# A change to a kernel

A Trainium2 kernel in raw Bass. Each change is traced through the code before it is run; then its result is given, and at the end why.

## The inputs

The reference program's inputs, by name, type and shape:

~~~text
L0_attn_x: float32 [2, 4096, 512]
L0_attn_time_maa_x: float32 [512]
L0_attn_time_maa: float32 [4, 1, 1, 512]
L0_attn_maa_w1: float32 [128, 512]
L0_attn_maa_w2: float32 [4, 32, 512]
L0_attn_decay_w1: float32 [64, 512]
L0_attn_decay_w2: float32 [64, 512]
L0_attn_aaa_w1: float32 [16, 512]
L0_attn_aaa_w2: float32 [16, 512]
L0_attn_kkk_w1: float32 [16, 512]
L0_attn_kkk_w2: float32 [16, 512]
L0_attn_gate_w1: float32 [128, 512]
L0_attn_gate_w2: float32 [128, 512]
L0_attn_ma_w1: float32 [16, 512]
L0_attn_ma_w2: float32 [16, 512]
L0_attn_mk_w1: float32 [16, 512]
L0_attn_mk_w2: float32 [16, 512]
L0_attn_time_decay: float32 [512]
L0_attn_time_faaaa: float32 [512]
L0_attn_time_aaaaa: float32 [512]
L0_attn_time_misc_a: float32 [512]
L0_attn_time_misc_k: float32 [512]
L0_attn_Wr: float32 [512, 512]
L0_attn_Wk: float32 [512, 512]
L0_attn_Wv: float32 [512, 512]
L0_attn_Wo: float32 [512, 512]
L0_attn_ln_w: float32 [512]
L0_attn_ln_b: float32 [512]
L0_ffn_weight_q: int8 [512, 512]
L0_ffn_weight_scale: float32 [512]
L0_ffn_bias: float32 [512]
~~~

## The kernel

This version passes the check below. Parts that the changes do not touch are left out, as marked.

~~~python
from contextlib import ExitStack
import concourse.bass as bass
from concourse import mybir
F32 = mybir.dt.float32
BF16 = mybir.dt.bfloat16
I32 = mybir.dt.int32
ALU = mybir.AluOpType
ACT = mybir.ActivationFunctionType
AX = mybir.AxisListType
P = 128
HS = 32
CHUNK = 32
HALF = CHUNK // 2
TB = 64
# ... lines 15 to 24 left out
def count(i, per_tile, k):
    return i * per_tile + k
def rwkv_ffn_kernel(nc, a, out):
    B, T, C = a["x"].shape
    KB = C // P
    QH = P // HS
    NC = TB // CHUNK
    G = KB * B * NC
    GS = KB * B
    TOK = B * TB
    W = KB * TOK
    NT = T // TB
    assert TOK == P and W == 512 and C % P == 0
    with ExitStack() as ctx:
        def sb(name, shape, dt=F32):
            return ctx.enter_context(nc.sbuf_tensor(name, shape, dt))
        def sem(name):
            return ctx.enter_context(nc.semaphore(name))
# ... lines 43 to 62 left out
        mask_b = sb("mask_b", [P, 2, CHUNK])
        mask_k = sb("mask_k", [P, 2, CHUNK])
        mask_half = sb("mask_half", [P, CHUNK])
        ident_half = sb("ident_half", [P, HALF])
# ... lines 67 to 76 left out
        xn = sb("xn", [P, C])
        xT = sb("xT", [P, KB, B, TB + 1])
        xx = sb("xx", [P, KB, B, TB])
        mix = xn[:].rearrange("p (k b t) -> p k b t", k=KB, b=B)
        lo = sb("lo", [P, TOK])
        XWA, XK, XV, XRG = range(4)
        xm = [sb(f"xm_{n}", [P, KB, B, TB]) for n in ("wa", "k", "v", "rg")]
        hid = [sb("hid_wa", [P, TOK]), sb("hid_k", [P // 2, TOK]), sb("hid_g", [P, TOK])]
        z = sb("z", [P, W])
        sig = sb("sig", [P, W])
        lnsig = sb("lnsig", [P, W])
        cum = sb("cum", [P, W])
        ga, gma, gmk = sb("ga", [P, W]), sb("gma", [P, W]), sb("gmk", [P, W])
        kraw, kk, sq, rn = (sb(n, [P, W]) for n in ("kraw", "kk", "sq", "rn"))
        kmod = sb("kmod", [P, G, CHUNK])
        kept = sb("kept", [P, W])
        pdec = sb("pdec", [P, G, CHUNK + 1])
# ... lines 94 to 100 stand in the diff
        bt, kt = sb("bt", [P, G, CHUNK]), sb("kt", [P, G, CHUNK])
        spare = w_ffn_int[:].rearrange("p k n two -> p (k n two)").bitcast(F32)
        spare_used = [0]
# ... lines 104 to 110 left out
        v_sum = sb("v_sum", [P, G])
        qk = in_spare(G)
        qkT = sb("qkT", [P, G, HS])
# ... lines 114 to 120 stand in the diff
        km = spare[:, spare_used[0]:spare_used[0] + 3 * G * CHUNK].rearrange("p (j g t) -> p j g t", j=3, t=CHUNK)
        bt2, kt2 = (in_spare(2 * G).rearrange("p (g h) t -> p g h t", h=2) for _ in range(2))
        tx = sb("tx", [P, G, CHUNK])
        rhs_sb = sb("rhs_sb", [P, GS, HS])
        u2 = sb("u2", [P, GS, 2, HS])
# ... lines 126 to 129 left out
        ysq = sq
        gn_var = sb("gn_var", [P, G])
        gn_rstd = rn
# ... lines 133 to 139 left out
        fb = [ctx.enter_context(nc.psum_tensor(f"bank{n}", [P, 512], F32)) for n in range(4)]
        bank_a, bank_b = (ctx.enter_context(nc.psum_tensor(f"bank_{n}", [P, 1024], F32)) for n in "ab")
        MIX_BANK = (1, 3, 2, 0)
# ... lines 143 to 146 left out
        (p_xT, p_lo, p_xm, p_hid, p_hg, p_z, p_gates, p_k, p_v, p_r) = (
            sem(f"p_{n}") for n in "xT lo xm hid hg z gates k v r".split())
        (v_st1, v_shift1, v_xx, v_mix, v_xm, v_w, v_cum, v_kk, v_sqT, v_kss, v_ss, v_rn, v_kkn, v_a, v_b,
         v_wm, v_k, v_q) = (
# ... lines 151 to 159 stand in the diff
        (v_vraw, v_vsum, v_vT, v_qkT, v_rk, v_blT, v_klT, v_pm, v_km, v_e, v_ptT, v_sums, v_te, v_t4, v_tx,
         v_teT, v_t, v_rhs, v_state, v_rkv) = (
            sem(f"v_{n}") for n in
            "vraw vsum vT qkT rk blT klT pm km e ptT sums te t4 tx teT t rhs state rkv".split())
        a_pw, a_u, a_y, a_g, a_b2, a_k2, a_vT2 = (sem(f"a_{n}") for n in "pw u y g b2 k2 vT2".split())
        g_qk, g_qkf, g_rkv, g_aqs = (sem(f"g_{n}") for n in "qk qkf rkv aqs".split())
        keys_moved, queries_moved = (sem(f"{n}_moved") for n in ("keys", "queries"))
        p_o, p_qT, p_ffn = (sem(f"p_{n}") for n in "o qT ffn".split())
        (v_ysqT, v_yvar, v_yrs, v_z1, v_yg, v_x2, v_st2, v_x2n, v_qs, v_q1, v_q2, v_ffn) = (
            sem(f"v_{n}") for n in "ysqT yvar yrs z1 yg x2 st2 x2n qs q1 q2 ffn".split())
        a_ysq, a_lnv, a_rstd, a_affine, a_qT = (sem(f"a_{n}") for n in "ysq lnv rstd affine qT".split())
        g_z3, g_rs2, g_x2b, g_out = (sem(f"g_{n}") for n in "z3 rs2 x2b out".split())
# ... lines 172 to 215 left out
        def quad(h):
            return slice(HS * h, HS * h + HS)
        def two_heads(h):
            return slice(2 * HS * h, 2 * HS * h + 2 * HS)
# ... lines 220 to 229 stand in the diff
            def load_x(i):
                sp.wait_ge(a_xn, count(i, 1, 0))
# ... lines 232 to 257 left out
            def move_queries(m):
                sp.wait_ge(g_aqs, count(m, 1, 1))
                sp.wait_ge(p_rhs, count(m, NC, 0))
                for pair in range(2):
                    sp.dma_start(streamed[P // 2:, :, pair], aq_state[two_heads(pair)]).then_inc(queries_moved, 16)
            def move_keys(m):
                sp.wait_ge(v_km, count(m, 1, 1))
                sp.wait_ge(v_klT, count(m, 1, 1))
                sp.wait_ge(p_rhs, count(m, NC, 0))
# ... lines 267 to 287 left out
            sp.wait_ge(stored, 32 * NT)
        @block.gpsimd
        def _(pool):
# ... lines 291 to 298 left out
            def constants():
# ... lines 300 to 323 left out
                pool.memset(xT[:, :, :, 0:1], 0.0).then_inc(const_done, 1)
            def masks():
                then(pool.memset(ident32[:], 0.0))
                for t in (mask_b, mask_k, mask_half):
                    then(pool.memset(t[:], 1.0))
                for h in range(QH):
                    q = quad(h)
# ... lines 331 to 333 left out
                    keep(mask_b[q, 0, :], -1, -1, 1)
                    keep(mask_b[q, 0, HALF:], -HALF, 1, 0)
                    keep(mask_b[q, 1, :], 0, -1, 1)
                    keep(mask_half[q, 0:HALF], HALF - 1, -1, 0)
                    keep(mask_half[q, HALF:], -HALF, 1, 0)
                nc.gpsimd.tensor_tensor(ident_half[:], ident32[:, 0:HALF], ident32[:, HALF:],
# ... lines 340 to 346 stand in the diff
                return t[:].rearrange("p (g t) -> p g t", t=CHUNK)
            def mul(out_, in0, in1):
                return nc.gpsimd.tensor_tensor(out_, in0, in1, ALU.mult)
            def add(out_, in0, in1):
                return nc.gpsimd.tensor_tensor(out_, in0, in1, ALU.add)
# ... lines 352 to 354 left out
            def mixed_inputs(i, first, last):
                for n in range(first, last + 1):
                    pool.wait_ge(v_xm, count(i, 4, n + 1))
                    add(xm[n][:], xm[n][:], xT[:, :, :, 1:]).then_inc(g_xm, 1)
# ... lines 359 to 363 left out
            def undecayed(i):
                pool.wait_ge(a_pinv, count(i, 1, 1))
                mul(kmod[:], by_chunk(kraw), pinv[:, :, 1:]).then_inc(g_kp, 1)
                pool.wait_ge(v_kkn, count(i, 1, 1))
                mul(kkp[:], by_chunk(kk), pinv[:, :, 1:]).then_inc(g_kkp, 1)
                pool.wait_ge(g_kp, count(i, 1, 1))
                pool.wait_ge(a_ew, count(i, 1, 1))
                mul(kmod[:], kmod[:], by_chunk(z)).then_inc(g_kz, 1)
            def bonus(m):
                pool.wait_ge(v_q, count(m, 1, 1))
                pool.wait_ge(v_k, count(m, 1, 1))
                mul(qk, aq[:, 1], kt[:]).then_inc(g_qk, 1)
            def weighted_bonus(m):
                pool.wait_ge(v_qkT, count(m, 1, 1))
                by_block = qkT[:].rearrange("p (k n) t -> p k n t", k=KB)
                mul(by_block, by_block, faaaa_T[:].unsqueeze(2).to_broadcast([P, KB, B * NC, HS])).then_inc(g_qkf, 1)
            def bonus_values(m):
                pool.wait_ge(v_rk, count(m, 1, 1))
                mul(qkT[:], vT_raw, rk[:].unsqueeze(2).to_broadcast([P, G, HS])).then_inc(g_rkv, 1)
            def state_queries(m):
                pool.wait_ge(v_q, count(m, 1, 1))
# ... lines 385 to 387 left out
                mul(aq_state[:, 2], ident32[:].unsqueeze(1).to_broadcast([P, G, HS]),
                    whole.to_broadcast([P, G, HS])).then_inc(g_aqs, 1)
            def add_bonus(n):
                pool.wait_ge(a_affine, count(n, 1, 1))
                add(yc[:], yc[:], rkv[:]).then_inc(g_z3, 1)
# ... lines 393 to 395 left out
            def residual_bias(n):
                pool.wait_ge(v_x2, count(n, 1, 1))
                add(x2b[:], xres[:], ffn_bias[:]).then_inc(g_x2b, 1)
            def finish_rows(n):
                pool.wait_ge(g_x2b, count(n, 1, 1))
                pool.wait_ge(v_ffn, count(n, 1, 1))
                add(o_sb[:], o_sb[:], x2b[:]).then_inc(g_out, 1)
# ... lines 403 to 441 left out
        def _(act):
            def run(out_, in_, func, **kw):
                return nc.scalar.activation(out_, in_, func, **kw)
            def normalised(i):
                act.wait_ge(v_shift1, count(i, 1, 1))
                act.wait_ge(p_lo, count(i, 1, 0))
                run(xn[:], xin[:], ACT.Identity, scale=rs1[:, 1:2], bias=shift1[:]).then_inc(a_xn, 1)
            def front_transposed(i):
                act.wait_ge(g_xm, count(i, 4, 0))
                act.wait_ge(v_mix, count(i, 1, 0))
                run(xT[:, :, :, 0:1], xT[:, :, :, TB:TB + 1], ACT.Copy).then_inc(a_carry, 1)
                act.wait_ge(a_carry, count(i, 1, 1))
                act.wait_ge(p_xT, count(i, 1, 1))
                run(xT[:, :, :, 1:], fb[3][:].rearrange("p (k b t) -> p k b t", k=KB, b=B),
                    ACT.Copy).then_inc(a_xT, 1)
            def low_rank(i):
                act.wait_ge(p_lo, count(i, 1, 1))
                run(lo[:], fb[3][:, 0:TOK], ACT.Tanh).then_inc(a_lo, 1)
            def hidden(i, n):
                act.wait_ge(p_hid, count(i, 2, n + 1))
                if n == 0:
                    run(hid[0][0:LIN, :], fb[3][0:LIN, 0:TOK], ACT.Tanh)
                    run(hid[0][LIN:, :], fb[3][LIN:, 0:TOK], ACT.Identity, bias=one_wa[LIN:, :]).then_inc(a_hid, 1)
                else:
                    run(hid[1][0:HS, :], fb[2][0:HS, 0:TOK], ACT.Tanh)
                    run(hid[1][HS:, :], fb[2][HS:LIN, 0:TOK], ACT.Identity, bias=one_k[HS:LIN, :]).then_inc(a_hid, 1)
            def gate_hidden(i):
                act.wait_ge(p_hg, count(i, 1, 1))
                act.wait_ge(p_g, count(i, 1, 0))
                run(hid[2][:], fb[1][:, 0:TOK], ACT.Tanh).then_inc(a_hg, 1)
            def keys(i):
                act.wait_ge(p_k, count(i, 1, 1))
                act.wait_ge(g_kp, count(i, 1, 0))
                run(kraw[:], fb[0][:], ACT.Copy, scale=-1.0).then_inc(a_k, 1)
            def decay_gate(i):
                act.wait_ge(p_z, count(i, 1, 1))
                run(z[:], fb[0][:], ACT.Copy).then_inc(a_z, 1)
                run(sig[:], fb[0][:], ACT.Sigmoid).then_inc(a_sig, 1)
            def squares(i):
# ... lines 481 to 484 left out
                run(sq[:], kk[:], ACT.Square).then_inc(a_sq, 1)
            def a_gate(i):
                act.wait_ge(p_gates, count(i, 1, 1))
                act.wait_ge(v_b, count(i, 1, 0))
                run(ga[:], fb[0][:], ACT.Sigmoid, scale=-1.0).then_inc(a_a, 1)
            def ma_gate(i):
                act.wait_ge(p_gates, count(i, 1, 1))
                run(gma[:], fb[2][:], ACT.Sigmoid, scale=-1.0).then_inc(a_ma, 1)
            def mk_gate(i):
                act.wait_ge(p_gates, count(i, 1, 1))
                run(gmk[:], fb[3][:], ACT.Sigmoid).then_inc(a_mk, 1)
            def log_sigmoid(i):
                act.wait_ge(a_sig, count(i, 1, 1))
                act.wait_ge(v_w, count(i, 1, 0))
                run(lnsig[:], sig[:], ACT.Ln, bias=sig_floor[:]).then_inc(a_lnsig, 1)
            def log_squares(i):
                act.wait_ge(v_ss, count(i, 1, 1))
                run(kss[:], kss[:], ACT.Ln, scale=SS_SCALE).then_inc(a_lnss, 1)
            def exponentials(i):
                act.wait_ge(a_lnss, count(i, 1, 1))
                run(kss[:], kss[:], ACT.Exp, scale=-0.5, bias=ss_shift[:]).then_inc(a_rn, 1)
# ... lines 506 to 508 left out
                run(pinv[:, :, 0:CHUNK], cum_c, ACT.Exp, scale=DECAY_SCALE).then_inc(a_pinv, 1)
                run(pdec[:, :, 0:CHUNK], cum_c, ACT.Exp, scale=-DECAY_SCALE).then_inc(a_p, 1)
# ... lines 511 to 520 stand in the diff
                run(val[:], fb[1][:], ACT.Copy).then_inc(a_v, 1)
            def power(m, k):
                act.wait_ge(p_pw, count(m, POWERS, k + 1))
                run(pw[:, :, 0, :], pairs(bank_a)[:, :, 0, :], ACT.Copy).then_inc(a_pw, 1)
            def by_parity(out_, in_):
                run(out_[:, :, 0, :], in_, ACT.Identity, scale=parity[:, 0:1])
# ... lines 527 to 533 stand in the diff
                act.wait_ge(keys_moved, count(m, 32, 0))
                by_parity(bt2, bt[:]).then_inc(a_b2, 1)
            def key_pairs(m):
                act.wait_ge(v_k, count(m, 1, 1))
                act.wait_ge(p_sk, count(m, 1, 0))
                by_parity(kt2, kt[:]).then_inc(a_k2, 1)
            def value_pairs(m):
                act.wait_ge(v_vT, count(m, 1, 1))
                act.wait_ge(p_rhs, count(m, NC, 0))
                for pair in range(2):
                    for h in range(2):
                        ins = run(stacked[:P // 2, pair, :, h, :], vT[two_heads(pair)], ACT.Identity,
                                  scale=parity[two_heads(pair), h:h + 1])
                ins.then_inc(a_vT2, 1)
            def outputs(m, c):
# ... lines 549 to 555 stand in the diff
                run(gate[:], fb[2][:], ACT.Copy).then_inc(a_g, 1)
            def squared_heads(n):
                act.wait_ge(a_y, count(n, NC, NC))
                act.wait_ge(v_ysqT, count(n, 1, 0))
                act.wait_ge(v_sqT, min(count(n + 1, 1, 1), NT))
                run(ysq[:], y_sb[:], ACT.Square).then_inc(a_ysq, 1)
            def exp_tables():
                nc.scalar.preload_act_table_set("natural_log_exp_and_others")
            def log_variance(n):
                act.wait_ge(v_yvar, count(n, 1, 1))
                run(gn_var[:], gn_var[:], ACT.Ln, scale=1.0 / HS, bias=gn_eps[:]).then_inc(a_lnv, 1)
            def inverse_deviation(n):
                act.wait_ge(a_lnv, count(n, 1, 1))
                run(gn_var[:], gn_var[:], ACT.Exp, scale=-0.5).then_inc(a_rstd, 1)
            def head_affine(n):
                act.wait_ge(v_z1, count(n, 1, 1))
                for k in range(KB):
                    c = slice(k * TOK, (k + 1) * TOK)
                    ins = run(yc[:, c], yc[:, c], ACT.Identity, scale=ln_w[:, k:k + 1], bias=ln_b[:, k:k + 1])
                ins.then_inc(a_affine, 1)
            def quantised(n):
                act.wait_ge(p_qT, count(n, 1, 1))
                run(qT[:], fb[1][:].bitcast(BF16)[:, 0:W].rearrange("p (k t) -> p k t", k=KB),
# ... lines 579 to 584 stand in the diff
                if project:
                    keys(i)
                if finish:
# ... lines 588 to 595 left out
                if finish:
# ... lines 597 to 616 left out
                if project:
                    log_squares(i)
                    exp_tables()
                    key_decay(i)
# ... lines 621 to 635 stand in the diff
                    hidden(j, 0)
# ... lines 637 to 643 stand in the diff
            act.wait_ge(ffn_done, 1)
            tile_step(1, finish=False)
            for i in range(2, NT - 1):
                tile_step(i)
            tile_step(NT - 1, mix=False)
            tile_step(NT, mix=False, project=False)
            tile_step(NT + 1, mix=False, project=False, solve=False)
        @block.vector
        def _(dve):
            V = nc.vector
            def tt(out_, in0, in1, op):
                return V.tensor_tensor(out_, in0, in1, op)
            def by_chunk(t):
                return t[:].rearrange("p (g t) -> p g t", t=CHUNK)
            def norm_input(i):
# ... lines 659 to 664 left out
                V.tensor_scalar(rs1[:, 0:1], mv1[:, 1:2], LN_EPS, None, ALU.add).then_inc(v_st1, 1)
            def norm_shift(i):
                dve.wait_ge(g_rs1, count(i, 1, 1))
                dve.wait_ge(a_xn, count(i, 1, 0))
                V.scalar_tensor_tensor(shift1[:], mv1[:, 0:1], -1.0, rs1[:, 1:2], ALU.mult,
                                       ALU.mult).then_inc(v_shift1, 1)
            def shift_mix(i):
                dve.wait_ge(a_xT, count(i, 1, 1))
                tt(xx[:], xT[:, :, :, 0:TB], xT[:, :, :, 1:], ALU.subtract).then_inc(v_xx, 1)
# ... lines 674 to 678 left out
            def mixed_inputs(i, first, last):
                for n in range(first, last + 1):
                    dve.wait_ge(p_xm, count(i, 1, 1))
                    g = (1, 2, 3, 0)[n]
                    bank = fb[MIX_BANK[n]]
# ... lines 684 to 688 left out
            def removal_keys(i):
                dve.wait_ge(p_gates, count(i, 1, 1))
                dve.wait_ge(a_k, count(i, 1, 1))
                tt(kk[:], fb[1][:], kraw[:], ALU.subtract).then_inc(v_kk, 1)
            def decay_sums(i):
                dve.wait_ge(a_sig, count(i, 1, 1))
                V.tensor_tensor_scan(cum[:, ::-1], chunk_reset[:], sig[:, ::-1], 0.0, ALU.mult,
                                     ALU.add).then_inc(v_cum, 1)
            def key_norm(i):
                dve.wait_ge(a_sq, count(i, 1, 1))
                V.transpose(by_chunk(rn), by_chunk(sq)).then_inc(v_sqT, 1)
                dve.wait_ge(v_sqT, count(i, 1, 1))
                V.tensor_reduce(kss[:], by_chunk(rn), AX.X, ALU.add).then_inc(v_kss, 1)
                dve.wait_ge(v_kss, count(i, 1, 1))
                V.tensor_scalar(kss[:], kss[:], KK_FLOOR, None, ALU.max).then_inc(v_ss, 1)
            def key_decay(i):
                dve.wait_ge(a_lnsig, count(i, 1, 1))
                tt(z[:], z[:], lnsig[:], ALU.min).then_inc(v_w, 1)
                dve.wait_ge(v_w, count(i, 1, 1))
                dve.wait_ge(a_mk, count(i, 1, 1))
                V.scalar_tensor_tensor(z[:], z[:], -0.5, gmk[:], ALU.add, ALU.mult).then_inc(v_wm, 1)
            def removal_directions(i):
                dve.wait_ge(a_rn, count(i, 1, 1))
                V.transpose(by_chunk(rn), kss[:].unsqueeze(2).to_broadcast([P, G, CHUNK])).then_inc(v_rn, 1)
                dve.wait_ge(v_rn, count(i, 1, 1))
                tt(kk[:], kk[:], rn[:], ALU.mult).then_inc(v_kkn, 1)
            def undecayed(i):
                dve.wait_ge(a_a, count(i, 1, 1))
                dve.wait_ge(g_kkp, count(i, 1, 1))
                V.scalar_tensor_tensor(bt[:], by_chunk(ga), -1.0, kkp[:], ALU.add, ALU.mult).then_inc(v_b, 1)
# ... lines 719 to 721 left out
                V.scalar_tensor_tensor(kt[:], by_chunk(kept), -1.0, kmod[:], ALU.add, ALU.mult).then_inc(v_k, 1)
            def decayed(i):
                dve.wait_ge(v_kkn, count(i, 1, 1))
                dve.wait_ge(a_p, count(i, 1, 1))
                dve.wait_ge(p_sk, count(i, 1, 0))
# ... lines 727 to 734 stand in the diff
                dve.wait_ge(v_vraw, count(m, 1, 1))
                V.tensor_reduce(v_sum[:], vT_raw, AX.X, ALU.add).then_inc(v_vsum, 1)
                dve.wait_ge(v_vsum, count(m, 1, 1))
                dve.wait_ge(a_vT2, count(m, 1, 0))
                V.scalar_tensor_tensor(vT[:], v_sum[:].unsqueeze(2).to_broadcast([P, G, HS]), -1.0 / HS, vT_raw,
                                       ALU.mult, ALU.add).then_inc(v_vT, 1)
            def token_major_keys(m):
                dve.wait_ge(v_k, count(m, 1, 1))
# ... lines 743 to 757 stand in the diff
                tt(km[:, 0:2].rearrange("p j g t -> p g j t"), pairs(bank_b), mask_k[:].unsqueeze(1).to_broadcast([P, G, 2, CHUNK]),
                   ALU.mult).then_inc(v_km, 1)
            def power(m, k):
# ... lines 761 to 768 stand in the diff
                   pw[:, :, 1, 0:HALF], ALU.add).then_inc(v_te, 1)
                tt(pw[:, :, 1, HALF:], bank_a[:, 0:G * CHUNK].rearrange("p (g t) -> p g t", t=CHUNK)[:, :, HALF:],
                   pw[:, :, 1, HALF:], ALU.add).then_inc(v_t4, 1)
# ... lines 772 to 777 stand in the diff
                   ALU.mult).then_inc(v_tx, 1)
            def inverse(m):
                dve.wait_ge(p_t, count(m, 1, 1))
                dve.wait_ge(v_tx, count(m, 1, 1))
                tt(tx[:, :, HALF:], bank_a[:, 0:G * HALF].rearrange("p (g t) -> p g t", t=HALF), tx[:, :, HALF:],
# ... lines 783 to 794 stand in the diff
                V.tensor_reduce(rk[:], qkT[:], AX.X, ALU.add).then_inc(v_rk, 1)
            def bonus_rows(m):
                dve.wait_ge(g_qk, count(m, 1, 1))
                V.transpose(qkT[:], qk).then_inc(v_qkT, 1)
            def bonus(m):
                dve.wait_ge(g_rkv, count(m, 1, 1))
                dve.wait_ge(g_z3, count(m, 1, 0))
                V.transpose(by_chunk(rkv), qkT[:]).then_inc(v_rkv, 1)
            def head_variance(n):
                dve.wait_ge(a_ysq, count(n, 1, 1))
                V.transpose(by_chunk(gn_rstd), by_chunk(ysq)).then_inc(v_ysqT, 1)
                dve.wait_ge(v_ysqT, count(n, 1, 1))
                V.tensor_reduce(gn_var[:], by_chunk(gn_rstd), AX.X, ALU.add).then_inc(v_yvar, 1)
            def head_norm(n):
                dve.wait_ge(a_rstd, count(n, 1, 1))
                V.transpose(by_chunk(gn_rstd), gn_var[:].unsqueeze(2).to_broadcast([P, G, CHUNK])).then_inc(v_yrs, 1)
                dve.wait_ge(v_yrs, count(n, 1, 1))
                tt(yc[:], y_sb[:], gn_rstd[:], ALU.mult).then_inc(v_z1, 1)
            def gate_heads(n):
                dve.wait_ge(g_z3, count(n, 1, 1))
                dve.wait_ge(a_g, count(n, 1, 1))
                tt(yc[:], yc[:], gate[:], ALU.mult).then_inc(v_yg, 1)
            def residual(n):
                dve.wait_ge(p_o, count(n, 1, 1))
                dve.wait_ge(res_loaded, count(n, 32, 32))
                tt(xres[:], fb[0][:], xres[:], ALU.add).then_inc(v_x2, 1)
# ... lines 821 to 826 left out
                V.tensor_scalar(rs2[:, 0:1], mv2[:, 1:2], LN_EPS, None, ALU.add).then_inc(v_st2, 1)
            def quantiser(n):
                dve.wait_ge(g_rs2, count(n, 1, 1))
                V.tensor_scalar(x2n[:], xres[:], mv2[:, 0:1], rs2[:, 1:2], ALU.subtract, ALU.mult).then_inc(v_x2n, 1)
# ... lines 831 to 833 left out
                V.tensor_scalar(qs[:, 1:2], qs[:, 0:1], Q_EPS, 1.0 / 127.0, ALU.max, ALU.mult).then_inc(v_qs, 1)
                dve.wait_ge(v_qs, count(n, 3, 2))
                V.reciprocal(qs[:, 2:3], qs[:, 1:2]).then_inc(v_qs, 1)
            def quantised_rows(n):
                dve.wait_ge(v_qs, count(n, 3, 3))
                V.tensor_scalar(x2n[:], x2n[:], qs[:, 2:3], ROUND, ALU.mult, ALU.add).then_inc(v_q1, 1)
                dve.wait_ge(v_q1, count(n, 1, 1))
                V.tensor_scalar(q_bf[:], x2n[:], ROUND, 127.0, ALU.subtract, ALU.min).then_inc(v_q2, 1)
            def feed_forward(n):
                dve.wait_ge(p_ffn, count(n, 1, 1))
                V.scalar_tensor_tensor(o_sb[:], fb[1][:], qs[:, 1:2], ffn_scale[:], ALU.mult,
                                       ALU.mult).then_inc(v_ffn, 1)
            def tile_step(i, mix=True, project=True, solve=True, finish=True):
# ... lines 847 to 852 stand in the diff
                    head_variance(n)
                if project:
# ... lines 855 to 864 left out
                if finish:
# ... lines 866 to 869 left out
                if finish:
# ... lines 871 to 880 left out
                if solve:
                    half_inverse(m)
# ... lines 883 to 888 stand in the diff
                if finish:
                    residual(n)
                if solve:
# ... lines 892 to 899 stand in the diff
                    mixed_inputs(j, XWA, XWA)
                    mixed_inputs(j, XK, XV)
                if solve:
                    bonus(m)
                if mix:
# ... lines 905 to 914 stand in the diff
            dve.wait_ge(mix_loaded, MIX_LOADED)
            tile_step(-1, project=False, solve=False, finish=False)
            tile_step(0, solve=False, finish=False)
# ... lines 918 to 921 left out
            V.transpose(faaaa_T[:], faaaa[:].unsqueeze(2).to_broadcast([P, KB, HS])).then_inc(ffn_done, 1)
            dve.wait_ge(masks_done, 1)
            tile_step(1, finish=False)
            for i in range(2, NT - 1):
                tile_step(i)
            tile_step(NT - 1, mix=False)
# ... lines 928 to 930 left out
        def _(pe):
# ... lines 932 to 950 left out
            def step_pairs(c):
                return head_pairs([(j, j * NC + c) for j in range(GS)])
            def both(t):
                return t.rearrange("p h t -> p (h t)")
            def transposed_input(i):
                pe.wait_ge(a_xn, count(i, 1, 1))
                pe.wait_ge(a_mk, count(i, 1, 0))
                for k in range(KB):
                    ins = nc.tensor.transpose(fb[3][:, k * TOK:(k + 1) * TOK], xn[:, k * P:(k + 1) * P], ident[:])
                ins.then_inc(p_xT, 1)
            def low_rank(i):
                pe.wait_ge(v_mix, count(i, 1, 1))
                full(fb[3], w_maa1, mix, [0]).then_inc(p_lo, 1)
# ... lines 964 to 970 stand in the diff
                if i >= 3:
                    pe.wait_ge(v_x2, count(i - 3, 1, 1))
                for o in range(KB):
                    for n in (XWA, XK, XV, XRG):
                        g = quad((1, 2, 3, 0)[n])
                        ins = mm(fb[MIX_BANK[n]][:, o * TOK:(o + 1) * TOK], w_maa2[g, o * P:(o + 1) * P], lo[g, :],
                                 start=True, stop=True)
                ins.then_inc(p_xm, 1)
            def hidden(i, n):
# ... lines 980 to 982 left out
                full(fb[(3, 2)[n]], w, x, [0]).then_inc(p_hid, 1)
# ... lines 984 to 990 left out
            def gates(i):
# ... lines 992 to 996 left out
                for o in range(KB):
                    for n in (AAA, MA, KKK, MK):
                        bank = fb[(0, 2, 1, 3)[n]]
# ... lines 1000 to 1004 left out
            def decay_gate(i):
                pe.wait_ge(a_a, count(i, 1, 1))
                second(fb[0], w_dec2, hid[0], range(KB)).then_inc(p_z, 1)
            def queries(i, blocks):
                if blocks[0] == 0:
                    pe.wait_ge(g_xm, count(i, 4, XRG + 1))
                    pe.wait_ge(a_ma, count(i, 1, 1))
                ins = full(fb[2], w_r, xm[XRG], blocks)
                if blocks[-1] == KB - 1:
                    ins.then_inc(p_r, 1)
            def gate_hidden(i):
                pe.wait_ge(a_v, count(i, 1, 1))
                full(fb[1], w_gate1, xm[XRG], [0]).then_inc(p_hg, 1)
            def values(i, blocks):
                if blocks[0] == 0:
                    pe.wait_ge(g_xm, count(i, 4, XV + 1))
                    pe.wait_ge(v_kk, count(i, 1, 1))
                ins = full(fb[1], w_v, xm[XV], blocks)
                if blocks[-1] == KB - 1:
# ... lines 1024 to 1030 stand in the diff
                    ins = mm(bank[q, 64 * n:64 * n + 64], both(keys_[q, g]),
                             aq[q, :, g], start=True, stop=True)
                return ins
# ... lines 1034 to 1043 stand in the diff
                    pe.wait_ge(v_e, count(m, 1, 1))
# ... lines 1045 to 1054 stand in the diff
                pe.wait_ge(v_ptT, count(m, POWERS + 1, POWERS + 1))
                for n, g, q in ALL:
                    ins = mm(bank_a[q, CHUNK * n:CHUNK * (n + 1)], pt[q, g, :], pw[q, g, 1, :], start=True, stop=True)
                ins.then_inc(p_t4, 1)
            def inverse(m):
                pe.wait_ge(v_teT, count(m, 1, 1))
                pe.wait_ge(v_t4, count(m, 1, 1))
                for n, g, q in ALL:
# ... lines 1063 to 1075 stand in the diff
                    for pair in range(2):
                        ins = mm(bank[two_heads(pair), 4 * CHUNK * j:4 * CHUNK * j + 3 * CHUNK],
                                 both(stacked[:, pair, g]), streamed[:, :, pair, g],
# ... lines 1079 to 1085 stand in the diff
                    ins = mm(bank[q, 4 * CHUNK * j + 3 * CHUNK:4 * CHUNK * (j + 1)], tx[q, g, :], rhs_sb[q, j, :],
# ... lines 1087 to 1099 stand in the diff
                if blocks[0] == 0:
                    pe.wait_ge(v_yg, count(n, 1, 1))
                    pe.wait_ge(a_sig, min(count(n + 2, 1, 1), NT))
                for k in blocks:
                    ins = mm(fb[0][:], yc[:, k * TOK:(k + 1) * TOK], w_o[:, k, :], start=(k == 0), stop=(k == KB - 1))
                if blocks[-1] == KB - 1:
                    ins.then_inc(p_o, 1)
            def quantised(n):
                pe.wait_ge(v_q2, count(n, 1, 1))
                pe.wait_ge(v_xm, min(count(n + 3, 4, XWA + 1), 4 * NT))
                pe.wait_ge(a_hg, min(count(n + 2, 1, 1), NT))
                for k in range(KB):
                    ins = nc.tensor.transpose(fb[1][:].bitcast(BF16)[:, k * TOK:(k + 1) * TOK],
                                              q_bf[:, k * P:(k + 1) * P], ident_bf[:])
                ins.then_inc(p_qT, 1)
            def feed_forward(n):
                pe.wait_ge(a_qT, count(n, 1, 1))
                for k in range(KB):
                    ins = mm(fb[1][:], qT[:, k, :], w_ffn[:, k, :], start=(k == 0), stop=(k == KB - 1))
# ... lines 1119 to 1127 stand in the diff
                if project:
                    gates(i)
                if solve:
                    power(m, 0)
                if project:
                    queries(i, [0])
# ... lines 1134 to 1137 left out
                if project:
                    queries(i, [1])
# ... lines 1140 to 1154 left out
                if finish:
# ... lines 1156 to 1161 left out
                if finish:
                    project_out(n, [3])
                if solve:
                    solve_step(m, 0)
                if project:
                    gate_hidden(i)
# ... lines 1168 to 1182 stand in the diff
                if finish:
                    feed_forward(n)
            pe.wait_ge(const_done, 1)
            pe.wait_ge(mix_loaded, MIX_LOADED)
            tile_step(-1, project=False, solve=False, finish=False)
            pe.wait_ge(project_loaded, PROJECT_LOADED)
            tile_step(0, solve=False, finish=False)
            pe.wait_ge(loaded, LOADED)
            pe.wait_ge(ffn_done, 1)
            tile_step(1, finish=False)
            for i in range(2, NT - 1):
                tile_step(i)
            tile_step(NT - 1, mix=False)
# ... lines 1196 to 1229 left out
~~~

## The check

Each version is built for the chip and then run in the instruction-level simulator with its race detector on. The run must end, and the outputs must be finite and agree with the reference within bounds. A version can fail by a data race, a semaphore race, a deadlock, NaN or inf, wrong values, a read of memory that it has not written, or a refusal by the build. The simulator fills memory that was never written with NaN and refuses most reads of bytes that still belong to an earlier tile. The race detector takes semaphore waits and drains, with what follows from them, as order. Queue order serves between TensorE's matmuls and transposes, except in the row-tile case below; on another engine it does not order a compute instruction's write after an earlier compute instruction's read, whatever the distance. It also counts as data races, when nothing orders them, two engines on one PSUM bank and 32-partition quadrant, reads included; two matmuls from different row tiles of one tiling mode into one bank and quadrant; and two Pool instructions in which different Q7 cores both read or both write the same 16 partitions, the cores being counted from each operand's start partition. A wait on an engine's compute instruction covers its earlier compute instructions. Most reads of SBUF or PSUM bytes last written under another tensor's name are refused, padding included.

## Change 1, to the kernel above

~~~diff
--- before.py
+++ after.py
@@ -94,7 +94,6 @@
         pinv = sb("pinv", [P, G, CHUNK + 1])
         kkp = sb("kkp", [P, G, CHUNK])
         kss = sb("kss", [P, G])
-        r_raw = sb("r_raw", [P, G, CHUNK])
         val = sb("val", [P, W])
         aq = sb("aq", [P, 2, G, CHUNK])
         aq_state = sb("aq_state", [P, 3, G, CHUNK])
@@ -114,7 +113,7 @@
         rk = sb("rk", [P, G])
         stacked = sb("stacked", [P, 2, G, 2, HS])
         streamed = sb("streamed", [P, 3, 2, G, CHUNK])
-        first = sb("first", [P, G, 4, CHUNK])
+        first = sb("first", [P, 6, G, CHUNK])
         pw = sb("pw", [P, G, 2, CHUNK])
         pt = in_spare(G)
         te = in_spare(G)
@@ -151,9 +150,9 @@
             sem(f"v_{n}") for n in
             "st1 shift1 xx mix xm w cum kk sqT kss ss rn kkn a b wm k q".split())
         (a_xn, a_carry, a_xT, a_lo, a_hid, a_hg, a_z, a_sig, a_a, a_ma, a_mk, a_k, a_sq, a_lnsig, a_p, a_pinv,
-         a_lnss, a_rn, a_ew, a_v, a_r) = (
+         a_lnss, a_rn, a_ew, a_v) = (
             sem(f"a_{n}") for n in
-            "xn carry xT lo hid hg z sig a ma mk k sq lnsig p pinv lnss rn ew v r".split())
+            "xn carry xT lo hid hg z sig a ma mk k sq lnsig p pinv lnss rn ew v".split())
         g_rs1, g_xm, g_keep, g_kp, g_kz, g_kkp = (sem(f"g_{n}") for n in "rs1 xm keep kp kz kkp".split())
         (p_sb, p_sk, p_pw, p_t4, p_t, p_rhs, p_u, p_s, p_g) = (
             sem(f"p_{n}") for n in "sb sk pw t4 t rhs u s g".split())
@@ -220,10 +219,8 @@
         def pairs(bank):
             return bank[:].rearrange("p (g j t) -> p g j t", j=2, t=CHUNK)
         RHS, OUT, NEW, SOL = range(4)
-        def step_bank(c):
-            return (bank_b, bank_a)[c]
-        def step_part(c, part):
-            return step_bank(c)[:].rearrange("p (g j t) -> p g j t", j=4, t=CHUNK)[:, :, part, :]
+        def step_part(part):
+            return bank_b[:].rearrange("p (g j t) -> p g j t", j=4, t=CHUNK)[:, :, part, :]
         POWERS = 3
         @block.sync
         def _(sp):
@@ -340,7 +337,7 @@
                                         ALU.add).then_inc(pool_const, 1)
                 steps[0] += 1
                 pool.wait_ge(pool_const, steps[0])
-                nc.gpsimd.tensor_tensor(first[:, :, 1, HALF:], ident_half[:].unsqueeze(1).to_broadcast([P, G, HALF]),
+                nc.gpsimd.tensor_tensor(first[:, 1, :, HALF:], ident_half[:].unsqueeze(1).to_broadcast([P, G, HALF]),
                                         ident_half[:].unsqueeze(1).to_broadcast([P, G, HALF]),
                                         ALU.mult).then_inc(masks_done, 1)
             def by_chunk(t):
@@ -511,10 +508,6 @@
             def key_decay(i):
                 act.wait_ge(v_wm, count(i, 1, 1))
                 run(z[:], z[:], ACT.Exp).then_inc(a_ew, 1)
-            def queries(i):
-                act.wait_ge(p_r, count(i, 1, 1))
-                act.wait_ge(v_q, count(i, 1, 0))
-                run(r_raw[:], fb[2][:].rearrange("p (g t) -> p g t", t=CHUNK), ACT.Copy).then_inc(a_r, 1)
             def values(i):
                 act.wait_ge(p_v, count(i, 1, 1))
                 act.wait_ge(v_vraw, count(i, 1, 0))
@@ -527,7 +520,7 @@
                 return run(out_[:, :, 1, :], in_, ACT.Identity, scale=parity[:, 1:2])
             def solution(m, c):
                 act.wait_ge(p_u, count(m, NC, c + 1))
-                by_parity(u2, step_part(c, SOL)).then_inc(a_u, 1)
+                by_parity(u2, step_part(SOL)).then_inc(a_u, 1)
             def removal_pairs(m):
                 act.wait_ge(v_b, count(m, 1, 1))
                 act.wait_ge(p_sb, count(m, 1, 0))
@@ -549,7 +542,7 @@
                 act.wait_ge(v_state, count(m, NC, c + 2))
                 act.wait_ge(v_z1, count(m, 1, 0))
                 run(y_sb[:].rearrange("p (g c t) -> p g c t", c=NC, t=CHUNK)[:, :, c, :],
-                    step_part(c, OUT), ACT.Copy).then_inc(a_y, 1)
+                    step_part(OUT), ACT.Copy).then_inc(a_y, 1)
             def output_gate(m):
                 act.wait_ge(p_g, count(m, 1, 1))
                 act.wait_ge(v_yg, count(m, 1, 0))
@@ -579,6 +572,9 @@
                     ACT.Copy).then_inc(a_qT, 1)
             def tile_step(i, mix=True, project=True, solve=True, finish=True):
                 j, m, n = i + 1, i - 1, i - 2
+                if finish:
+                    solution(n, 1)
+                    outputs(n, 1)
                 if solve:
                     removal_pairs(m)
                     key_pairs(m)
@@ -621,15 +617,11 @@
                     exponentials(i)
                 if mix:
                     low_rank(j)
-                if project:
-                    queries(i)
                 if solve:
                     solution(m, 0)
                     output_gate(m)
                 if project:
                     gate_hidden(i)
-                if solve:
-                    solution(m, 1)
                 if finish:
                     quantised(n)
                 if mix:
@@ -637,7 +629,6 @@
                     hidden(j, 1)
                 if solve:
                     outputs(m, 0)
-                    outputs(m, 1)
             act.wait_ge(const_done, 1)
             tile_step(-1, project=False, solve=False, finish=False)
             tile_step(0, solve=False, finish=False)
@@ -727,8 +718,8 @@
                 dve.wait_ge(g_aqs, count(i, 1, 0))
                 dve.wait_ge(g_qk, count(i, 1, 0))
                 tt(aq[:, 0], by_chunk(kk), pdec[:, :, 0:CHUNK], ALU.mult).then_inc(v_a, 1)
-                dve.wait_ge(a_r, count(i, 1, 1))
-                tt(aq[:, 1], r_raw[:], pdec[:, :, 1:], ALU.mult).then_inc(v_q, 1)
+                dve.wait_ge(p_r, count(i, 1, 1))
+                tt(aq[:, 1], by_chunk(fb[2]), pdec[:, :, 1:], ALU.mult).then_inc(v_q, 1)
             def token_major_values(m):
                 dve.wait_ge(a_v, count(m, 1, 1))
                 V.transpose(vT_raw, by_chunk(val)).then_inc(v_vraw, 1)
@@ -743,15 +734,16 @@
                 dve.wait_ge(p_sk, count(m, 1, 1))
                 dve.wait_ge(keys_moved, count(m, 32, 0))
                 V.transpose(km[:, 2], kt[:]).then_inc(v_klT, 1)
-                V.transpose(first[:, :, 3, :], bt[:]).then_inc(v_blT, 1)
+                V.transpose(first[:, 3 + 2 * (m % 2)], bt[:]).then_inc(v_blT, 1)
             def scores_b(m):
                 dve.wait_ge(p_sb, count(m, 1, 1))
-                tt(first[:, :, 0:3:2, :], pairs(bank_a), mask_b[:].unsqueeze(1).to_broadcast([P, G, 2, CHUNK]),
+                own = 2 + 2 * (m % 2)
+                tt(first[:, 0:own + 1:own].rearrange("p j g t -> p g j t"), pairs(bank_a), mask_b[:].unsqueeze(1).to_broadcast([P, G, 2, CHUNK]),
                    ALU.mult).then_inc(v_pm, 1)
-                tt(first[:, :, 1, 0:HALF], pairs(bank_a)[:, :, 0, HALF:],
+                tt(first[:, 1, :, 0:HALF], pairs(bank_a)[:, :, 0, HALF:],
                    mask_half[:, 0:HALF].unsqueeze(1).to_broadcast([P, G, HALF]), ALU.mult).then_inc(v_e, 1)
                 dve.wait_ge(v_pm, count(m, 1, 1))
-                V.transpose(pt, first[:, :, 0, :]).then_inc(v_ptT, 1)
+                V.transpose(pt, first[:, 0]).then_inc(v_ptT, 1)
             def scores_k(m):
                 dve.wait_ge(p_sk, count(m, 1, 1))
                 dve.wait_ge(keys_moved, count(m, 32, 0))
@@ -761,8 +753,8 @@
                 dve.wait_ge(p_pw, count(m, POWERS, k + 1))
                 dve.wait_ge(a_pw, count(m, POWERS, k + 1))
                 V.transpose(pt, pairs(bank_a)[:, :, 0, :]).then_inc(v_ptT, 1)
-                before = first if k == 0 else pw
-                tt(pw[:, :, 1, :], pairs(bank_a)[:, :, 1, :], before[:, :, 1, :], ALU.add).then_inc(v_sums, 1)
+                before = first[:, 1] if k == 0 else pw[:, :, 1, :]
+                tt(pw[:, :, 1, :], pairs(bank_a)[:, :, 1, :], before, ALU.add).then_inc(v_sums, 1)
             def half_inverse(m):
                 dve.wait_ge(p_t4, count(m, 1, 1))
                 tt(te[:, :, HALF:], bank_a[:, 0:G * CHUNK].rearrange("p (g t) -> p g t", t=CHUNK)[:, :, 0:HALF],
@@ -772,6 +764,7 @@
                 dve.wait_ge(v_te, count(m, 1, 1))
                 V.transpose(pt, te).then_inc(v_teT, 1)
                 dve.wait_ge(v_t4, count(m, 1, 1))
+                dve.wait_ge(p_u, count(m, NC, 0))
                 tt(tx[:].rearrange("p g (a t) -> p g a t", a=2),
                    pw[:, :, 1, HALF:].unsqueeze(2).to_broadcast([P, G, 2, HALF]),
                    mask_half[:].rearrange("p (a t) -> p a t", a=2).unsqueeze(1).to_broadcast([P, G, 2, HALF]),
@@ -783,12 +776,12 @@
                    ALU.add).then_inc(v_t, 1)
             def right_hand_sides(m, c):
                 dve.wait_ge(p_rhs, count(m, NC, c + 1))
-                V.transpose(rhs_sb[:], step_part(c, RHS)).then_inc(v_rhs, 1)
+                V.transpose(rhs_sb[:], step_part(RHS)).then_inc(v_rhs, 1)
             def update_state(m, c):
                 dve.wait_ge(p_s, count(m, NC, c + 1))
                 for h in range(QH):
                     to = stacked[quad(2 + h % 2), h // 2, :, h % 2, :].rearrange("p (g c) t -> p g c t", c=NC)
-                    ins = V.transpose(to[:, :, 1 - c, :], step_part(c, NEW)[quad(h)])
+                    ins = V.transpose(to[:, :, 1 - c, :], step_part(NEW)[quad(h)])
                 ins.then_inc(v_state, 1)
             def bonus_sums(m):
                 dve.wait_ge(g_qkf, count(m, 1, 1))
@@ -847,6 +840,9 @@
                 j, m, n = i + 1, i - 1, i - 2
                 if mix:
                     norm_input(j)
+                if finish:
+                    right_hand_sides(n, 1)
+                    update_state(n, 1)
                 if solve:
                     scores_b(m)
                 if finish:
@@ -883,6 +879,7 @@
                     inverse(m)
                 if project:
                     removal_directions(i)
+                    decayed(i)
                 if solve:
                     right_hand_sides(m, 0)
                     bonus_sums(m)
@@ -892,8 +889,6 @@
                     update_state(m, 0)
                 if finish:
                     quantiser(n)
-                if solve:
-                    right_hand_sides(m, 1)
                 if finish:
                     quantised_rows(n)
                 if mix:
@@ -905,10 +900,6 @@
                     mixed_inputs(j, XRG, XRG)
                 if project:
                     undecayed(i)
-                if solve:
-                    update_state(m, 1)
-                if project:
-                    decayed(i)
                 if finish:
                     feed_forward(n)
             dve.wait_ge(const_done, 1)
@@ -964,7 +955,7 @@
             def mixed_inputs(i):
                 pe.wait_ge(a_lo, count(i, 1, 1))
                 pe.wait_ge(a_hg, count(i, 1, 0))
-                pe.wait_ge(a_r, count(i, 1, 0))
+                pe.wait_ge(v_q, count(i, 1, 0))
                 pe.wait_ge(a_sig, count(i, 1, 0))
                 if i >= 2:
                     pe.wait_ge(a_g, count(i - 2, 1, 1))
@@ -1024,7 +1015,7 @@
                     ins.then_inc(p_v, 1)
             def output_gate(m):
                 pe.wait_ge(a_hg, count(m, 1, 1))
-                pe.wait_ge(a_r, min(count(m + 1, 1, 1), NT))
+                pe.wait_ge(v_q, min(count(m + 1, 1, 1), NT))
                 second(fb[2], w_gate2, hid[2], range(KB)).then_inc(p_g, 1)
             def scores(bank, keys_):
                 for n, g, q in head_pairs([(g, g) for g in range(G)]):
@@ -1034,10 +1025,11 @@
             def scores_b(m):
                 pe.wait_ge(v_q, count(m, 1, 1))
                 pe.wait_ge(a_b2, count(m, 1, 1))
-                pe.wait_ge(a_y, count(m, NC, 0))
+                pe.wait_ge(v_t, count(m, 1, 0))
                 scores(bank_a, bt2).then_inc(p_sb, 1)
             def scores_k(m):
                 pe.wait_ge(a_k2, count(m, 1, 1))
+                pe.wait_ge(a_y, count(m, NC, 0))
                 scores(bank_b, kt2).then_inc(p_sk, 1)
             def power(m, k):
                 if k == 0:
@@ -1045,10 +1037,9 @@
                 else:
                     pe.wait_ge(v_sums, count(m, POWERS, k))
                 pe.wait_ge(v_ptT, count(m, POWERS + 1, k + 1))
-                source = first if k == 0 else pw
                 for n, g, q in ALL:
                     ins = mm(bank_a[q, 64 * n:64 * n + 64], pt[q, g, :],
-                             source[q, g, 0:2].rearrange("p j t -> p (j t)"), start=True, stop=True)
+                             first[q, 0:2, g] if k == 0 else both(pw[q, g]), start=True, stop=True)
                 ins.then_inc(p_pw, 1)
             def half_inverse(m):
                 pe.wait_ge(v_sums, count(m, POWERS, POWERS))
@@ -1063,13 +1054,13 @@
                     ins = mm(bank_a[q, HALF * n:HALF * (n + 1)], pt[q, g, :], pw[q, g, 1, HALF:], start=True, stop=True)
                 ins.then_inc(p_t, 1)
             def from_values_and_state(m, c):
-                bank = step_bank(c)
+                bank = bank_b
                 if c == 0:
                     pe.wait_ge(a_vT2, count(m, 1, 1))
                     pe.wait_ge(keys_moved, count(m, 32, 32))
                     pe.wait_ge(queries_moved, count(m, 32, 32))
                 if c == 1:
-                    pe.wait_ge(v_t, count(m, 1, 1))
+                    pe.wait_ge(a_y, count(m, NC, 1))
                 pe.wait_ge(v_state, count(m, NC, c + 1))
                 for j in range(GS):
                     g = j * NC + c
@@ -1079,7 +1070,7 @@
                                  start=(j % 4 == 0), stop=False, skip_group_check=True)
                 ins.then_inc(p_rhs, 1)
             def solve_step(m, c):
-                bank = step_bank(c)
+                bank = bank_b
                 pe.wait_ge(v_t, count(m, 1, 1))
                 pe.wait_ge(v_rhs, count(m, NC, c + 1))
                 for j, g, q in step_systems(c):
@@ -1087,13 +1078,14 @@
                              start=False, stop=True, skip_group_check=True)
                 ins.then_inc(p_u, 1)
             def from_solutions(m, c):
-                bank = step_bank(c)
+                bank = bank_b
+                own = 2 + 2 * (m % 2)
                 if c == 0:
                     pe.wait_ge(v_blT, count(m, 1, 1))
                 pe.wait_ge(a_u, count(m, NC, c + 1))
                 for j, g, q in step_pairs(c):
                     ins = mm(bank[q, 4 * CHUNK * j + CHUNK:4 * CHUNK * j + 3 * CHUNK], both(u2[q, j]),
-                             first[q, g, 2:4].rearrange("p j t -> p (j t)"), start=False, stop=True,
+                             first[q, own:own + 2, g], start=False, stop=True,
                              skip_group_check=True)
                 ins.then_inc(p_s, 1)
             def project_out(n, blocks):
@@ -1119,9 +1111,16 @@
                 ins.then_inc(p_ffn, 1)
             def tile_step(i, mix=True, project=True, solve=True, finish=True):
                 j, m, n = i + 1, i - 1, i - 2
+                if finish:
+                    from_values_and_state(n, 1)
                 if project:
                     keys(i, [0, 1])
+                if finish:
+                    solve_step(n, 1)
+                if project:
                     keys(i, [2, 3])
+                if finish:
+                    from_solutions(n, 1)
                 if solve:
                     scores_b(m)
                     scores_k(m)
@@ -1168,15 +1167,10 @@
                 if solve:
                     from_solutions(m, 0)
                     output_gate(m)
-                    from_values_and_state(m, 1)
                 if mix:
                     mixed_inputs(j)
-                if solve:
-                    solve_step(m, 1)
                 if finish:
                     quantised(n)
-                if solve:
-                    from_solutions(m, 1)
                 if mix:
                     hidden(j, 0)
                     hidden(j, 1)
~~~

### Trace

1. Hunks, in order.
- `r_raw` goes; `first` becomes `[P, 6, G, CHUNK]` (was 4 planes per g).
- `a_r` goes.
- `step_part(part)` always views `bank_b`; `step_bank` goes.
- Pool's identity half goes to `first[:, 1, :, HALF:]`.
- ACT `queries` goes; `solution` and `outputs` read `bank_b`; for c=1 they move to the start of the next step, with index n.
- DVE `decayed` reads `fb[2]` after `p_r`, and moves between `removal_directions(i)` and `right_hand_sides(m, 0)`.
- `first` planes: 0 = P, 1 = E, pair 2,3 or 4,5 by `m % 2`.
- `half_inverse` gains `p_u >= 2m`.
- DVE chunk-1 RHS and state update move to the next step.
- PE: waits on `a_r` become waits on `v_q`; `scores_b` waits `v_t`; `scores_k` waits `a_y`; chunk 1 is interleaved with `keys(i)`.

2. Planes of `first`. For even m, `own` = 2 and `0:3:2` gives planes 0,2; for odd m, `own` = 4 and `0:5:4` gives 0,4. The rearrange gives [P,16,2,32], matching `pairs(bank_a)`. `bt` goes to 3 or 5. `from_solutions` reads `own:own + 2`, hence 2,3 or 4,5, as [64,2,32] against 64 output columns. `power` with k=0 reads `first[q, 0:2, g]`, P then E, as before. `scores` already gives a matmul a moving operand of that form, `aq[q, :, g]`. Every plane has a writer before its reader; plane 1 is Pool's upper half plus the `v_e` half.

3. Is a pair overwritten while chunk 1 of the previous tile still needs it? In step 2, n=0 reads planes 2,3 and m=1 writes 4,5. In step 3, m=2 writes 2,3; its DVE write waits `p_sb` for m=2, a PE instruction behind `from_solutions(0, 1)`. `token_major_keys` waits `p_sk`, later still. Planes 0 and 1 were last read by PE `power(n, 0)` and by DVE `power` and transposes; `p_sb` follows PE's wait on `v_t`, which covers those DVE reads too.

4. `bank_a` now holds scores, powers and inverses. Its last read in tile n is the add ending in `v_t`. `scores_b(m)` waits `v_t >= m`, tiles 0..m-1. ACT's bank reads precede via DVE's `a_pw` wait. No step part is left there.

5. `bank_b`, a middle trip with m=4, n=3 (step 5). `from_values_and_state(3, 1)` waits `a_y >= 7`, which is `outputs(3, 0)`; that one waits `v_state >= 8`, the initial increment plus seven updates, update(3,0) being the seventh. RHS was read before `p_u`, SOL by ACT before its OUT copy. Chunk 1 then runs p_rhs, v_rhs, p_u, a_u, p_s, v_state = 9, a_y = 8. `scores_k(4)` waits `a_y >= 8`. `from_values_and_state(4, 0)` waits `keys_moved`, and `move_keys` waits `v_km`, the read of the scores. Each pair of engines is apart on this bank. `start=(j % 4 == 0)` falls on the first matmul per bank and row pair, so has_written bits from chunk 0 are cleared.

6. Buffers that now live longer. `tx` is read by `solve_step(n, 1)`; the first write of m's `tx` waits `p_u >= 2m`, exactly that instruction. `rhs_sb`: `right_hand_sides(n, 1)` waits a `p_rhs` issued after `solve_step(n, 0)`; `right_hand_sides(m, 0)` waits one after `solve_step(n, 1)`. `u2`: `solution` waits `p_u`, behind the previous `from_solutions` on PE. `stacked` values: `value_pairs(m)` waits `p_rhs >= 2m`. `streamed`: both moves carry the same wait. State rows: update(n,1) waits `p_s`, after all earlier reads.

7. `y_sb`: `outputs(m, 0)` at the end of step i waits `v_z1 >= m`, so `head_norm(n)` has read tile n. `squared_heads(n)` waits `a_y >= 2n + 2`, and chunk 1 precedes it on ACT. `head_norm` waits `a_rstd`, whose chain contains the squares.

8. `fb[2]` read by DVE. The operation has one PSUM input and an SBUF input and writes SBUF; legal. Next writers: `output_gate(m)` waits `v_q >= min(i + 1, NT)`, `mixed_inputs(j)` waits `v_q >= j = i + 1`. The earlier `ma_gate` read is behind `a_ma` in PE `queries`. At i=0, `mixed_inputs(1)` needs `v_q` = 1, from `decayed(0)`. At step NT the min gives NT.

9. `v_q(i)` now comes before `undecayed(i)` on DVE. Did someone use it to cover `undecayed`? `gma` and `gmk` are overwritten after `p_gates`; PE passes `scores_k`, whose `a_k2` wait rests on `v_k`, before `gates`. `kmod`: Pool waits `a_pinv`, and ACT passed `key_pairs` with `v_k` first. `bonus` on Pool waits `v_k` itself. `bt`: the rewrite waits `g_kkp`, behind `v_kkn(i)`, behind the DVE transpose of the old `bt`. `kk`: DVE itself waits `g_kkp`, Pool's read, in `undecayed(i)` before the rewrite; for the read in `decayed(i)`, the rewrite waits `p_gates`, behind PE's `v_q` wait. `aq` is protected by `p_sk`, `g_aqs` and `g_qk` at count i. All covered.

10. Could the early `decayed(i)` deadlock? It waits `p_r(i)`, `a_p(i)`, `g_aqs`, `g_qk`. PE issues `p_r` before `solve_step(m, 0)`: no `queries` call stands between that and `from_solutions(m, 0)`, and the old ACT `queries(i)` preceded `solution(m, 0)`, which `from_solutions` needs. `solve_step` is PE's first wait on `v_rhs(m, 0)`. `g_qk` was needed by `bonus_rows`, necessarily ahead of `bonus_sums`, and none of the printed calls from `half_inverse` on is it. `a_p` comes just after `a_rn`, already needed by `removal_directions`. `g_aqs` is needed for `p_rhs(m, 0)` anyway. No cycle.

11. Chunk-1 cycle at step start: PE needs `a_y(n, 0)`, the last ACT call of the previous step, then `keys(i)`, whose inputs belong to that step; ACT waits `p_u`, DVE waits `p_rhs` and `p_s`. `keys` needs nothing that ACT or DVE does later in the step, as far as printed; its own waits are left out. The tail: `tile_step(NT + 1)` has finish on, so chunk 1 of NT-1 runs. The first finish is i=2, n=0.

12. Space: `first` +4096 bytes, `r_raw` -2048, net +2048 per partition. The total cannot be formed from printed lines; whether an omitted line uses `a_r` is not shown either.

13. Weighing: no fault found. The riskiest new access is `from_solutions(n, 1)` beside tile m's writes to `first`, closed by the parity planes and `p_sb`; next is the rewrite of `tx`, closed by `dve.wait_ge(p_u, count(m, NC, 0))`. The remaining risk is SBUF space or a left-out wait. The forecast is a pass.

Verdict before the run: it passes the check (chance of passing: 85 in 100).

### Result

The version passed the check.

## Why change 1 passed

A near version deadlocked:

~~~text
DeadlockException: Deadlock detected!
simulate(): machine quiescent with 25 timeline(s) still parked — deadlock:
  core 0 I-10940: parked on SemWait { wait: SyncWait { sync_type: semaphore, id: 113, ant_name: Some("p_xm"), wait_mode: sem_ge_imm, wait_value: Some(2), wait_reg: None }, receive_overhead_ns: 7 }
  core 0 I-1536: parked on SemWait { wait: SyncWait { sync_type: semaphore, id: 125, ant_name: Some("v_xm"), wait_mode: sem_ge_imm, wait_value: Some(5), wait_reg: None }, receive_overhead_ns: 35 }
[cut]
~~~

From that version to this one:

~~~diff
--- before.py
+++ after.py
@@ -880,4 +880,5 @@
                 if project:
                     removal_directions(i)
+                    decayed(i)
                 if solve:
                     right_hand_sides(m, 0)
@@ -900,6 +901,4 @@
                 if project:
                     undecayed(i)
-                if project:
-                    decayed(i)
                 if finish:
                     feed_forward(n)
~~~

The easiest place to break is the position of `decayed(i)` on DVE. With `r_raw` gone, its `tt(aq[:, 1], by_chunk(fb[2]), ...)` is the last reader of the query bank. PE `mixed_inputs(j)` now waits `pe.wait_ge(v_q, count(i, 1, 0))`, which for j is `v_q >= j`, the increment of `decayed(j - 1)`. DVE's own `mixed_inputs(j, XWA, XWA)` waits `p_xm`, which PE gives only after that wait. So `decayed(i)` must come before it on the DVE queue; the added line after `removal_directions(i)` puts it there.

The near version issues it after `undecayed(i)`. Its message fits j = 1: DVE's wait is `p_xm >= 2`, which is `count(1, 1, 1)`, and Pool's is `v_xm >= 5`, which is `count(1, 4, 1)`. PE likely sat at `v_q >= 1`; that entry is cut. DVE cannot reach `decayed(0)`, so nothing moves.

The rule comes from the code and the message: an engine's queue runs its waits in program order. In the earlier kernel a late `decayed(i)` was harmless because PE waited `a_r`, given by ACT's copy, whose own waits were for `p_r(i)` and, from DVE, the previous tile's `v_q`, not this tile's. With the early place, `p_r(i)` and `a_p(i)` do not depend on anything later in DVE's step, as far as printed.

On a chip. No chip run of this version is shown, and a pass in the simulator leaves that open.

The trace in hindsight. The forecast was right. Step 8 met the deciding wait ("At i=0, `mixed_inputs(1)` needs `v_q` = 1, from `decayed(0)`"), and step 10 showed that the early place has no cycle. Neither said that DVE `mixed_inputs(j)` waits `p_xm`, so that a late `decayed(i)` must hang; step 13 ranked `first` and `tx` as riskiest instead. Steps 10, 11 and 12 rested partly on left-out lines: the call sites of `bonus_rows` and the last `queries` blocks, the waits of `keys`, and the SBUF total with any unseen `a_r`. The pass settles these for the simulator and the build. The trace named no second fault.

To carry over. When a staging copy is dropped and the bank's release moves to another engine's semaphore, check that this engine issues the releasing instruction before its own first wait on what the bank's next writer produces.
